# A change to a kernel

A Trainium2 kernel in raw Bass. Each change is traced through the code before it is run; then its result is given, and at the end why.

## The inputs

The reference program's inputs, by name, type and shape:

~~~text
r_uid: int32 [1024]
r_mid: int32 [1024]
r_cat: int32 [1024]
r_historical_mid: int32 [1024, 200]
r_historical_cat: int32 [1024, 200]
r_mask: int32 [1024, 200]
L0_rec_user_table: float32 [100000, 64]
L0_rec_mat_table: float32 [1000000, 64]
L0_rec_cat_table: float32 [1000, 64]
L0_rec_lau_w1: float32 [512, 256]
L0_rec_lau_b1: float32 [256]
L0_rec_lau_w2: float32 [256, 128]
L0_rec_lau_b2: float32 [128]
L0_rec_lau_w3: float32 [128, 1]
L0_rec_lau_b3: float32 [1]
L0_rec_bn0_g: float32 [448]
L0_rec_bn0_b: float32 [448]
L0_rec_mlp_w1: float32 [448, 512]
L0_rec_mlp_b1: float32 [512]
L0_rec_bn1_g: float32 [512]
L0_rec_bn1_b: float32 [512]
L0_rec_mlp_w2: float32 [512, 256]
L0_rec_mlp_b2: float32 [256]
L0_rec_bn2_g: float32 [256]
L0_rec_bn2_b: float32 [256]
L0_rec_mlp_w3: float32 [256, 2]
L0_rec_mlp_b3: float32 [2]
~~~

## The kernel

This version passes the check below. Parts that the changes do not touch are left out, as marked.

~~~python
from contextlib import ExitStack
import concourse.bass as bass
from concourse import mybir
F32 = mybir.dt.float32
I32 = mybir.dt.int32
F16 = mybir.dt.float16
BF16 = mybir.dt.bfloat16
ALU = mybir.AluOpType
ACT = mybir.ActivationFunctionType
AX = mybir.AxisListType
P = 128
B, T, E = 1024, 200, 64
F = 2 * E
GB = 16
U = P // GB
J = T // U
G = B // GB
RING = 4
NP = 2 * T
H1, H2 = 256, 128
C1 = H1 // P
WR = 4
PAIRS = GB // 2
K = 13
QUAD = 4
QUADS = [(j, min(QUAD, K - j)) for j in range(0, K, QUAD)]
CAT_AT = {1 + n: (j // QUAD, j, min(2, K - j)) for n, j in enumerate(range(0, K, 2))}
QUAD_AT = {2 * i: i for i in range(len(QUADS))}
PLAIN = [(j, min(QUAD, J - j)) for j in range(K, J, QUAD)]
TR_AT = {4: [QUADS[0], PLAIN[0]], 5: [QUADS[1], PLAIN[1]], 6: PLAIN[2:], 7: QUADS[2:3]}
TR_LAST = QUADS[3]
SUM_FROM = 6
SUM_KEPT = 9
TR_ORDER = [chunk for q in sorted(TR_AT) for chunk in TR_AT[q]] + [TR_LAST]
NCH = len(TR_ORDER)
BT = B // P
M1, M2, NO = 512, 256, 2
DX = 7 * E
EPS = 1e-5
NCAT = 1000
NC = -(-NCAT // P)
BIG = 2.0 ** 31
HALF = 512
def build(nc, ins, out):
    with ExitStack() as ctx:
        def sb(name, shape, dt=F32):
            return ctx.enter_context(nc.sbuf_tensor(name, shape, dt))
        def sem(name):
            return ctx.enter_context(nc.semaphore(name))
# ... lines 50 to 66 left out
        xT = sb("xT", [P, 4, B])
# ... lines 68 to 108 left out
        gb0 = sb("gb0", [P, 2, 4])
        gb1 = sb("gb1", [P, 3, M1 // P])
        gb2 = sb("gb2", [P, 3, M2 // P])
        b3m = sb("b3m", [P, NO])
        st = sb("st", [P, 4, 2, 6])
        mv = sb("mv", [P, 4, 2])
        bs = sb("bs", [P, 7, 4])
# ... lines 116 to 123 left out
        w1m = mlpw[:, 0:4 * M1].rearrange("p (c n) -> p c n", c=4)
        w2m = mlpw[:, 4 * M1:4 * M1 + (M1 // P) * M2].rearrange("p (c n) -> p c n", n=M2)
        y1 = h2w[:, 0:4 * B].rearrange("p (c n) -> p c n", c=4)
        y2 = histT[:, :, :, :].rearrange("p a b n -> p (a b n)")[:, 0:2 * B].rearrange("p (c n) -> p c n", c=2)
        ps = [ctx.enter_context(nc.psum_tensor(f"ps{i}", [P, 512], F32)) for i in range(8)]
# ... lines 129 to 144 left out
        mlp_ready = sem("mlp_ready")
# ... lines 146 to 154 left out
        tr_out = sem("tr_out")
        catf_ready = sem("catf_ready")
        row_done = sem("row_done")
        row_out = sem("row_out")
        onehot_ready = sem("onehot_ready")
        cat_done = sem("cat_done")
        cat_out = sem("cat_out")
# ... lines 162 to 164 left out
        h1_ready = sem("h1_ready")
        h1_split = sem("h1_split")
        l2_done = sem("l2_done")
        h2_ready = sem("h2_ready")
# ... lines 169 to 173 left out
        mx_ready = sem("mx_ready")
        mxt_done = sem("mxt_done")
        gm_ready = sem("gm_ready")
        gmx_ready = sem("gmx_ready")
        nmx_done = sem("nmx_done")
        nmx_ready = sem("nmx_ready")
        exp_done = sem("exp_done")
        rsb_ready = sem("rsb_ready")
        rden_ready = sem("rden_ready")
        pr_ready = sem("pr_ready")
        wsum_ready = sem("wsum_ready")
        sums_out = sem("sums_out")
        bn_dve = sem("bn_dve")
        mlp_pe = sem("mlp_pe")
        mlp_act = sem("mlp_act")
        out_ready = sem("out_ready")
        var_ready = sem("var_ready")
        root_ready = sem("root_ready")
        stored = sem("stored")
        setup_dve_chain = sem("dve_chain")
        mid_v = ins["r_historical_mid"].rearrange("b (u j) -> (b u) j", u=U)
        cat_v = ins["r_historical_cat"].rearrange("b (u j) -> (b u) j", u=U)
        mask_v = ins["r_mask"].rearrange("(g b) (u j) -> (b u) g j", g=G, u=U)
        def columns(half, q):
            return half.rearrange("p (j b u) -> p b j u", j=J, u=U)[:, 2 * q:2 * q + 2, :, :]
        NCAT2 = len(CAT_AT)
        NG = 2 * J - K
        NWD = 6
        NMD = 15
        block = ctx.enter_context(nc.Block())
        @block.sync
        def _(sp):
            for k, n in enumerate(("r_mid", "r_cat", "r_uid")):
                sp.dma_start(cidx[:, k, :], ins[n].rearrange("(p k) -> p k", k=BT)).then_inc(cidx_ready, 16)
            for s in range(RING):
                sp.dma_start(idx[:, s, 0, :], mid_v[s * P:(s + 1) * P, :]).then_inc(idx_ready[s], 16)
                sp.dma_start(idx[:, s, 1, :], cat_v[s * P:(s + 1) * P, :]).then_inc(idx_ready[s], 16)
            sp.dma_start(w1[:, :, :], w["lau_w1"].rearrange("(c p) n -> p c n", p=P)).then_inc(weights_ready, 16)
            sp.dma_start(w2[:, :, :], w["lau_w2"].rearrange("(c p) n -> p c n", p=P)).then_inc(weights_ready, 16)
            sp.dma_start(w3[:, :], w["lau_w3"]).then_inc(weights_ready, 16)
            sp.dma_start(b1v, w["lau_b1"].rearrange("(c p) -> p c", p=P), allow_slow_non_contiguous=True).then_inc(weights_ready, 16)
            sp.dma_start(b2v, w["lau_b2"].rearrange("(p a) -> p a", a=1)).then_inc(weights_ready, 16)
            sp.dma_start(b3v, w["lau_b3"].rearrange("(a n) -> a n", a=1).broadcast_to([P, 1])).then_inc(weights_ready, 16)
            full = NCAT // P * P
            sp.dma_start(tabf[:, 0:NC - 1, :], w["cat_table"][0:full, :].rearrange("(c p) e -> p c e", p=P)).then_inc(table_ready, 16)
            sp.dma_start(tabf[0:NCAT - full, NC - 1, :], w["cat_table"][full:NCAT, :]).then_inc(table_ready, 16)
            sp.dma_start(mraw, mask_v).then_inc(mask_ready, 16)
            sp.dma_start(w3m[:, :, :], w["mlp_w3"].rearrange("(c p) n -> p c n", p=P)).then_inc(mlp_ready, 16)
            for k, n in enumerate(("bn0_g", "bn0_b")):
                sp.dma_start(gb0[0:E, k, 0:1], w[n][0:E].rearrange("(p a) -> p a", a=1)).then_inc(mlp_ready, 16)
                sp.dma_start(gb0[:, k, 1:4], w[n][E:DX].rearrange("(c p) -> p c", p=P), allow_slow_non_contiguous=True).then_inc(mlp_ready, 16)
            for k, n in enumerate(("bn1_g", "bn1_b", "mlp_b1")):
                sp.dma_start(gb1[:, k, :], w[n].rearrange("(c p) -> p c", p=P), allow_slow_non_contiguous=True).then_inc(mlp_ready, 16)
            for k, n in enumerate(("bn2_g", "bn2_b", "mlp_b2")):
                sp.dma_start(gb2[:, k, :], w[n].rearrange("(c p) -> p c", p=P), allow_slow_non_contiguous=True).then_inc(mlp_ready, 16)
            sp.dma_start(b3m[:, :], w["mlp_b3"].rearrange("(a n) -> a n", a=1).broadcast_to([P, NO])).then_inc(mlp_ready, 16)
            with sp.Fori(1, G // RING) as it:
                for s in range(RING):
                    sp.wait_ge(gathered[s], it * (NG * 16))
                    sp.sem_inc(load_begun, 1)
                    sp.wait_ge(catf_ready, it * RING + (s - RING + 1))
                    row = it * (RING * P) + s * P
                    sp.dma_start(idx[:, s, 0, :], mid_v[bass.ds(row, P), :]).then_inc(idx_ready[s], 16)
                    sp.dma_start(idx[:, s, 1, :], cat_v[bass.ds(row, P), :]).then_inc(idx_ready[s], 16)
            sp.wait_ge(cat_done, G * NCAT2)
            sp.dma_start(w1m[0:E, 0, :], w["mlp_w1"][0:E, :]).then_inc(mlp_ready, 16)
            sp.dma_start(w1m[:, 1:4, :], w["mlp_w1"][E:DX, :].rearrange("(c p) n -> p c n", p=P)).then_inc(mlp_ready, 16)
            sp.dma_start(w2m[:, :, :], w["mlp_w2"].rearrange("(c p) n -> p c n", p=P)).then_inc(mlp_ready, 16)
            sp.wait_ge(out_ready, 1)
            sp.dma_start(out.rearrange("(p k) n -> p k n", k=BT), outs[:, :, :]).then_inc(stored, 16)
            sp.wait_ge(stored, 16)
        @block.gpsimd
        def _(pool):
            def gather(dst, table, col, done):
                nc.gpsimd.indirect_dma_start(out=dst, out_offset=None, in_=table,
                                             in_offset=bass.IndirectOffsetOnAxis(ap=col, axis=0)).then_inc(done, 16)
            nc.gpsimd.memset(onesP[:, :], 1.0).then_inc(consts0, 1)
            nc.gpsimd.memset(neg1[:, :], -1.0).then_inc(consts0, 1)
            nc.gpsimd.iota(cati[:, :], pattern=[[P, NC]], base=0, channel_multiplier=1).then_inc(consts, 1)
            pool.wait_ge(cidx_ready, 48)
            for k in range(BT):
                gather(curg[:, k, 0:E], w["mat_table"], cidx[:, 0, k:k + 1], cur_ready)
                gather(curg[:, k, E:F], w["cat_table"], cidx[:, 1, k:k + 1], cur_ready)
                gather(userg[:, k, :], w["user_table"], cidx[:, 2, k:k + 1], cur_ready)
            pool.wait_ge(consts0, 2)
            nc.gpsimd.affine_select(out=ident[:, :], in_=onesP[:, :], compare_op=ALU.is_equal, fill=0.0, base=0,
                                    pattern=[[-1, P]], channel_multiplier=1).then_inc(consts0, 1)
            sv = same[:, :].rearrange("p (b u) -> p b u", u=U)
            ov = onesP[:, :].rearrange("p (b u) -> p b u", u=U)
            nc.gpsimd.affine_select(out=sv, in_=ov, compare_op=ALU.is_ge, fill=0.0, base=0,
                                    pattern=[[-U, GB], [0, U]], channel_multiplier=1).then_inc(consts0, 1)
            nc.gpsimd.affine_select(out=blk[:, :], in_=onesP[:, 0:GB], compare_op=ALU.is_ge, fill=0.0, base=0,
                                    pattern=[[-U, GB]], channel_multiplier=1).then_inc(consts0, 1)
            pool.wait_ge(consts0, 5)
            nc.gpsimd.affine_select(out=sv, in_=sv, compare_op=ALU.is_ge, fill=0.0, base=U - 1,
                                    pattern=[[U, GB], [0, U]], channel_multiplier=-1).then_inc(consts, 1)
            nc.gpsimd.affine_select(out=blk[:, :], in_=blk[:, :], compare_op=ALU.is_ge, fill=0.0, base=U - 1,
                                    pattern=[[U, GB]], channel_multiplier=-1).then_inc(consts, 1)
            with pool.Fori(0, G // RING) as it:
                for s in range(RING):
                    pool.wait_ge(idx_ready[s], it * 32 + 32)
                    pool.wait_ge(hist_free, it * RING + (s + 1))
                    pool.sem_inc(gather_begun, 1)
                    for j in range(J):
                        gather(hist[s][:, j, 0:E], w["mat_table"], idx[:, s, 0, j:j + 1], gathered[s])
                        if j >= K:
                            gather(hist[s][:, j, E:F], w["cat_table"], idx[:, s, 1, j:j + 1], gathered[s])
        @block.tensor
        def _(pe):
# ... lines 283 to 294 left out
            pe.wait_ge(consts, 3)
            mm(ps[5][:, 64:64 + G], same[:, :], cnt[:, :], start=True, stop=True).then_inc(setup_pe, 1)
            pe.wait_ge(setup_dve, 2)
            for c in range(C1):
# ... lines 299 to 303 left out
            def transpose_chunk(it, s, chunk):
                g = it * RING + s
                k = TR_ORDER.index(chunk)
                n = g * NCH + k
                if k == 0:
                    pe.wait_ge(gathered[s], it * (NG * 16) + NG * 16)
                if not (type(n) is int and n < 2):
                    pe.wait_ge(tr_out, n - 1)
                j0, nj = chunk
                if j0 < K:
                    pe.wait_ge(cat_out, g * NCAT2 + (j0 + nj + 1) // 2)
                for j in range(nj):
                    t = nc.tensor.transpose(tr_ps[(s * NCH + k) % 2][:, j * P:(j + 1) * P], hist[s][:, j0 + j, :], ident[:, :])
                t.then_inc(tr_done, 1)
            def spread_categories(g, i):
                if i == 0:
                    pe.wait_ge(catf_ready, g + 1)
                n = g * len(QUADS) + i
                if not (type(n) is int and n < 1):
                    pe.wait_ge(row_out, n)
                j0, nj = QUADS[i]
                for j in range(nj):
                    t = mm(row_ps[:, j * P:(j + 1) * P], catf[:, j0 + j:j0 + j + 1].broadcast_to([P, P]), identh[:, :],
                           start=True, stop=True)
                t.then_inc(row_done, 1)
            def category_rows(g, s, q, between):
                i, j0, nj = CAT_AT[q]
                n = g * NCAT2 + j0 // 2
                pe.wait_ge(onehot_ready, g * len(QUADS) + (i + 1))
                if not (type(n) is int and n < 1):
                    pe.wait_ge(cat_out, n)
                slot = (s * len(QUADS) + i) % 2
                for j in range(nj):
# ... lines 337 to 343 left out
            def layer2(n, q, at, between):
                pe.wait_ge(h1_split, n * 2 + 2)
                if not (type(n) is int and n < 1):
                    pe.wait_ge(h2_ready, n)
                for c in range(C1):
                    for wp, hp in ((0, 0), (0, 1), (1, 0)):
                        t = mm(l2_ps[:, 0:NP], w2p[:, c, wp, :], h1T[:, q % 2, c, hp, :], start=(c + wp + hp == 0),
                               stop=(c * wp == 1))
                    if c == 0:
                        between(at)
                t.then_inc(l2_done, 1)
                between(at)
            def scores(b, bs_):
                pe.wait_ge(h2_split, b * PAIRS + PAIRS)
                if not (type(b) is int and b < 1):
                    pe.wait_ge(sums_out, b)
                for j in range(J):
                    for part in range(2):
                        t = mm(s_ps[:, 3 * j:3 * j + 3], h2T[:, bs_ % 2, part, j * P:(j + 1) * P], w3p[:, :],
                               start=(part == 0), stop=(part == 1))
                t.then_inc(l3_done, 1)
            def sum_tile(g, s, j):
                if j == 0:
                    pe.wait_ge(wsum_ready, g - 1)
                t = mm(sum_ps, hist[(s + 2) % RING][:, j, :], wsum[:, j, :, :].rearrange("p k b -> p (k b)"),
                       start=(j == 0), stop=(j == J - 1), skip_group_check=True)
                if j == J - 1:
                    pe.wait_ge(rsb_ready, g - 1)
                    mm(den_ps, onesP[:, :], rsb[:, :], start=True, stop=True, skip_group_check=True).then_inc(hist_free, 1)
            def step(it, s, tr, main, back):
                g = it * RING + s
                tiles = list(range(J))
                def between(q, n=1):
                    if back and q >= SUM_FROM and (n > 1 or len(tiles) > SUM_KEPT):
                        for j in tiles[:n]:
                            sum_tile(g, s, j)
                        del tiles[:n]
                for q in range(PAIRS):
                    if tr and q in QUAD_AT:
                        spread_categories(g, QUAD_AT[q])
                    if main:
                        n = (g - 1) * PAIRS + q
                        if q == 0:
                            pe.wait_ge(tr_out, g * NCH)
                        pe.wait_ge(weff_ready, n + 1)
                        for c in range(C1):
                            if not (type(n) is int and n < 1):
                                pe.wait_ge(h1_ready, n * 2 + (c - 1))
                            for r in range(2):
                                t = mm(l1_ps[c][:, r * T:(r + 1) * T], weff[:, q % WR, r, c * P:(c + 1) * P],
                                       histT[:, (s + 1) % 2, 2 * q + r, :], start=True, stop=True)
                                if r == 0:
                                    between(q)
                            t.then_inc(l1_done, 1)
                            between(q)
                    if q == 0 and back:
                        layer2((g - 1) * PAIRS - 1, PAIRS - 1, q, between)
                    if tr and q == PAIRS - 1:
                        for chunk in TR_AT[q]:
                            transpose_chunk(it, s, chunk)
                        category_rows(g, s, q, between)
                    if q > 0 and main:
                        layer2((g - 1) * PAIRS + q - 1, q - 1, q, between)
                    if back and q == 2:
                        scores(g - 2, s)
                    if tr and q in CAT_AT and q < PAIRS - 1:
                        category_rows(g, s, q, between)
                    if back and q == 3:
                        pe.wait_ge(mx_ready, g - 1)
                        nc.tensor.transpose(mx_ps, mx[:, :], ident[:, :]).then_inc(mxt_done, 1)
                    if back and q == 4:
                        pe.wait_ge(gmx_ready, g - 1)
                        mm(nmx_ps, gmx[0:1, :], neg1[:, :], start=True, stop=True).then_inc(nmx_done, 1)
                    if tr and q in TR_AT and q < PAIRS - 1:
                        for chunk in TR_AT[q]:
                            transpose_chunk(it, s, chunk)
                    if q == PAIRS - 1:
                        between(q, 2)
                        if tr:
                            transpose_chunk(it, s, TR_LAST)
                        between(q, J)
            for s in range(RING):
                step(0, s, True, s >= 1, s >= 2)
            with pe.Fori(1, G // RING) as it:
                for s in range(RING):
                    step(it, s, True, True, True)
            step(G // RING, 0, False, True, True)
            step(G // RING, 1, False, False, True)
            pe.wait_ge(mlp_ready, NMD * 16)
            pe.wait_ge(bn_dve, 1)
            for c in range(4):
                for h in range(2):
                    for k in range(4):
                        kp = E if k == 0 else P
                        t = mm(ps[2 * c + h][:, :], w1m[0:kp, k, c * P:(c + 1) * P], xT[0:kp, k, h * HALF:(h + 1) * HALF],
                               start=(k == 0), stop=(k == 3))
                    t.then_inc(mlp_pe, 1)
            pe.wait_ge(bn_dve, 2)
            for c in range(2):
                for h in range(2):
                    for k in range(4):
                        t = mm(ps[2 * c + h][:, :], w2m[:, k, c * P:(c + 1) * P], y1[:, k, h * HALF:(h + 1) * HALF],
                               start=(k == 0), stop=(k == 3))
                    t.then_inc(mlp_pe, 1)
            pe.wait_ge(bn_dve, 3)
            yv = y2.rearrange("p c (b k) -> p c k b", k=BT)
            for k in range(BT):
                for c in range(2):
                    t = mm(ps[4][:, k * NO:(k + 1) * NO], yv[:, c, k, :], w3m[:, c, :], start=(c == 0), stop=(c == 1))
            t.then_inc(mlp_pe, 1)
        @block.scalar
        def _(act):
            def step(it, s, tr, main, back):
                g = it * RING + s
                ms = (s - 1) % RING
                for q in range(PAIRS):
                    if tr and q in QUAD_AT:
                        row_copy(g, QUAD_AT[q])
                    if main:
                        n = (g - 1) * PAIRS + q
                        if q == 0:
                            act.wait_ge(cur_out, g)
                        if not (type(n) is int and n < 2):
                            act.wait_ge(l2_done, n - 1)
                        for c in range(C1):
                            act.wait_ge(l1_done, n * 2 + (c + 1))
                            if not (type(n) is int and n < 1):
                                act.wait_ge(h1_split, n * 2 + (c - 1))
                            for dst in (h1f[:, c, :], h1T[:, q % 2, c, 0, :]):
                                for r in range(2):
                                    a = nc.scalar.activation(dst[:, r * T:(r + 1) * T],
                                                             l1_ps[c][:, r * T:(r + 1) * T], ACT.Tanh,
                                                             bias=cb_s[:, ms, c, 2 * q + r:2 * q + r + 1], scale=0.5)
                            a.then_inc(h1_ready, 1)
                    if q == 0 and back:
                        tanh2((g - 1) * PAIRS - 1, s, PAIRS - 1)
                    if back and q == 5:
                        act.wait_ge(nmx_ready, g - 1)
                        nc.scalar.activation(ex[:, :], scm[:, :], ACT.Exp, bias=nmx[:, :],
                                             accum_out=rs[:, :]).then_inc(exp_done, 1)
                    if q > 0 and main:
                        if q == 1 and back and not (type(g) is int and g < 3):
                            act.wait_ge(l3_done, g - 2)
                        tanh2((g - 1) * PAIRS + q - 1, s + 1, q - 1)
            def row_copy(g, i):
                n = g * len(QUADS) + i
                nj = QUADS[i][1]
                act.wait_ge(row_done, n + 1)
                if not (type(n) is int and n < 1):
                    act.wait_ge(onehot_ready, n)
                nc.scalar.activation(catrow[:, 0:nj * P], row_ps[:, 0:nj * P], ACT.Identity).then_inc(row_out, 1)
            def tanh2(n, hs, q):
                act.wait_ge(l2_done, n + 1)
                if not (type(n) is int and n < 2):
                    act.wait_ge(h2_split, n - 1)
                nc.scalar.activation(h2f[:, q % 2, :], l2_ps[:, 0:NP], ACT.Tanh, bias=b2f, scale=0.5)
                nc.scalar.activation(columns(h2T[:, hs % 2, 0, :], q), l2_ps[:, 0:NP].rearrange("p (b j u) -> p b j u", b=2, u=U),
                                     ACT.Tanh, bias=b2f, scale=0.5).then_inc(h2_ready, 1)
            act.wait_ge(setup_dve, 3)
            for s in range(RING):
                step(0, s, True, s >= 1, s >= 2)
            with act.Fori(1, G // RING) as it:
                for s in range(RING):
                    step(it, s, True, True, True)
            step(G // RING, 0, False, True, True)
            step(G // RING, 1, False, False, True)
            def root(which, n):
                act.wait_ge(var_ready, which + 1)
                nc.scalar.activation(bs[:, 5, 0:n], bs[:, 4, 0:n], ACT.Sqrt).then_inc(root_ready, 1)
            act.wait_ge(mlp_ready, NMD * 16)
            root(0, 4)
            for c in range(4):
                for h in range(2):
                    act.wait_ge(mlp_pe, 2 * c + h + 1)
                    nc.scalar.activation(y1[:, c, h * HALF:(h + 1) * HALF], ps[2 * c + h][:, :], ACT.Identity,
                                         bias=gb1[:, 2, c:c + 1]).then_inc(mlp_act, 1)
            root(1, 4)
            for c in range(2):
                for h in range(2):
                    act.wait_ge(mlp_pe, 8 + 2 * c + h + 1)
                    nc.scalar.activation(y2[:, c, h * HALF:(h + 1) * HALF], ps[2 * c + h][:, :], ACT.Identity,
                                         bias=gb2[:, 2, c:c + 1]).then_inc(mlp_act, 1)
            root(2, 2)
        @block.vector
        def _(dve):
            v = nc.vector
            chain = [0]
            order = setup_dve_chain
            def link(i):
                chain[0] += 1
                i.then_inc(order, 1)
                dve.wait_ge(order, chain[0])
            link(v.memset(table[:, NC - 1, :, :], 0.0))
            dve.wait_ge(table_ready, 32)
            for c0, c1, kp in ((0, NC - 1, P), (NC - 1, NC, NCAT - (NC - 1) * P)):
                rest = tabf[0:kp, c0:c1, :]
                for part in range(3):
                    link(v.tensor_copy(table[0:kp, c0:c1, part, :], rest))
                    if part < 2:
                        link(v.tensor_tensor(rest, rest, table[0:kp, c0:c1, part, :], ALU.subtract))
# ... lines 544 to 563 left out
            v.tensor_scalar(off[:, :, :], valid[:, :, :], -1.0, BIG, ALU.add, ALU.mult)
            v.tensor_reduce(cnt[:, :], maskf[:, :, :], AX.X, ALU.add).then_inc(setup_dve, 1)
            dve.wait_ge(setup_pe, 1)
            for h in range(2):
# ... lines 568 to 577 left out
            v.tensor_scalar(b3f, ps[5][:, 0:1], b3v, None, ALU.add)
            v.tensor_scalar(vec[:, 6:8], b1v, 0.5, None, ALU.mult).then_inc(order, 1)
            chain[0] += 1
            dve.wait_ge(order, chain[0])
            dve.wait_ge(setup_pe, 3)
            for c in range(C1):
                for h in range(2):
                    i = v.tensor_scalar(cbT[:, c, h * HALF:(h + 1) * HALF], ps[2 * c + h][:, :], 0.5, vec[:, 6 + c:7 + c],
                                        ALU.mult, ALU.add)
            i.then_inc(setup_dve, 1)
            dve.wait_ge(setup_dve, 3)
            two = [(nj + 1) // 2 for _, nj in QUADS]
            CAT_TAIL = {i: sum((two * 2)[len(two) + i - 1:len(two)]) for i in range(2)}
            def effective(n, cs, q):
                if not (type(n) is int and n < WR):
                    dve.wait_ge(l1_done, n * 2 - 2 * (WR - 1))
                for r in range(2):
                    i = v.scalar_tensor_tensor(weff[:, q % WR, r, :], w1[:, 3, :], cur_s[:, cs % RING, 2 * q + r:2 * q + r + 1],
                                               wbc[:, :], ALU.mult, ALU.add)
                i.then_inc(weff_ready, 1)
            def split(n, hs, q):
                dve.wait_ge(h2_ready, n + 1)
                v.tensor_tensor(columns(h2T[:, hs % 2, 1, :], q), h2f[:, q % 2, :].rearrange("p (b j u) -> p b j u", b=2, u=U),
                                columns(h2T[:, hs % 2, 0, :], q), ALU.subtract).then_inc(h2_split, 1)
            def split1(n, q):
                for c in range(C1):
                    dve.wait_ge(h1_ready, n * 2 + (c + 1))
                    v.tensor_tensor(h1T[:, q % 2, c, 1, :], h1f[:, c, :], h1T[:, q % 2, c, 0, :],
                                    ALU.subtract).then_inc(h1_split, 1)
            def step(it, s, tr, main, back):
                g = it * RING + s
                for q in range(PAIRS):
                    if tr and q == 0:
                        dve.wait_ge(idx_ready[s], it * 32 + 32)
                        if not (type(g) is int and g < 1):
                            dve.wait_ge(row_done, g * len(QUADS))
                        v.tensor_copy(catf[:, :], idx[:, s, 1, 0:K]).then_inc(catf_ready, 1)
                    if tr and q == 0:
                        if not type(it) is int:
                            dve.wait_ge(h1_ready, (g - RING + 1) * (2 * PAIRS))
                        v.tensor_scalar(cur_s[:, s, :], xT[:, 1, bass.ds(g * GB, GB)], 1.0, None, ALU.mult)
                        v.tensor_scalar(cb_s[:, s, :, :], cbT[:, :, bass.ds(g * GB, GB)], 1.0, None,
                                        ALU.mult).then_inc(cur_out, 1)
                        if type(it) is int and s == 0:
                            dve.wait_ge(cur_out, 1)
                            effective(0, 0, 0)
                            effective(1, 0, 1)
                    if main and q < PAIRS - 2:
                        effective((g - 1) * PAIRS + q + 2, s - 1, q + 2)
                    if main and q >= PAIRS - 2 and tr:
# ... lines 628 to 632 left out
                    if back and q == 4:
                        dve.wait_ge(mxt_done, g - 1)
                        v.tensor_reduce(gm[:, :], mx_ps.rearrange("p (b u) -> p b u", u=U), AX.X, ALU.max).then_inc(gm_ready, 1)
                        dve.wait_ge(gm_ready, g - 1)
                        v.tensor_copy(gmx[:, :].rearrange("p (b u) -> p b u", u=U),
                                      gm[:, :].unsqueeze(2).broadcast_to([1, GB, U])).then_inc(gmx_ready, 1)
                    if tr and q in QUAD_AT:
                        i = QUAD_AT[q]
                        n = g * len(QUADS) + i
                        slot, nj = (s * len(QUADS) + i) % 2, QUADS[i][1]
                        dve.wait_ge(row_out, n + 1)
                        if not (type(n) is int and n < 2):
                            dve.wait_ge(cat_done, g * NCAT2 + (2 * (i - 2) + 2 if i >= 2 else -CAT_TAIL[i]))
                        for c in range(NC):
                            h = v.tensor_scalar(onehot[:, slot, c, 0:nj * P], catrow[:, 0:nj * P], catid[:, c:c + 1], None,
# ... lines 648 to 654 left out
                    if back and q == 5:
                        dve.wait_ge(exp_done, g - 1)
                        v.tensor_scalar(rsb[:, :], blk[:, :], rs[:, 0:1], None, ALU.mult).then_inc(rsb_ready, 1)
                        v.tensor_tensor(pr[:, :], ex[:, :], maskf[:, bass.ds(g - 2, 1), :].rearrange("p a j -> p (a j)"),
                                        ALU.mult).then_inc(pr_ready, 1)
                        dve.wait_ge(pr_ready, g - 1)
                        v.tensor_tensor(wsum[:, :, 0, :], pr[:, :].unsqueeze(2).broadcast_to([P, J, GB]),
                                        blk[:, :].unsqueeze(1).broadcast_to([P, J, GB]), ALU.mult).then_inc(wsum_ready, 1)
                    if tr and q in CAT_AT:
                        i, j0, nj = CAT_AT[q]
                        dve.wait_ge(cat_done, g * NCAT2 + (j0 // 2 + 1))
                        if q == 1 and not type(it) is int:
                            dve.wait_ge(hist_free, g + 1)
                        v.tensor_reduce(hist[s][:, j0:j0 + nj, E:F],
                                        cat_ps[:, 0:nj * 3 * E].rearrange("p (j s e) -> p j e s", j=nj, s=3), AX.X,
                                        ALU.add).then_inc(cat_out, 1)
                    if back and q == 4:
                        dve.wait_ge(nmx_done, g - 1)
# ... lines 673 to 686 left out
                    if back and q == 2:
                        m = g - 2
                        dve.wait_ge(l3_done, g - 1)
                        v.tensor_reduce(s3[:, :], s_ps.rearrange("p (j w) -> p j w", w=3), AX.X, ALU.add).then_inc(parts_added, 1)
                        dve.wait_ge(parts_added, g - 1)
                        v.scalar_tensor_tensor(sc[:, :], s3[:, :], b3f, valid[:, bass.ds(m, 1), :].rearrange("p a j -> p (a j)"),
                                               ALU.add, ALU.mult).then_inc(biased, 1)
                        dve.wait_ge(biased, g - 1)
                        v.tensor_tensor(scm[:, :], sc[:, :], off[:, bass.ds(m, 1), :].rearrange("p a j -> p (a j)"),
                                        ALU.add).then_inc(masked, 1)
                        dve.wait_ge(masked, g - 1)
                        v.tensor_reduce(mx[:, :], scm[:, :], AX.X, ALU.max).then_inc(mx_ready, 1)
            def sums_copy(m):
                dve.wait_ge(hist_free, RING + m + 1)
                v.reciprocal(rden[:, :], den_ps).then_inc(rden_ready, 1)
                v.tensor_scalar(xT[:, 3, bass.ds(m * GB, GB)], sum_ps[:, GB:2 * GB], 1.0, None, ALU.mult)
                dve.wait_ge(rden_ready, m + 1)
                v.tensor_tensor(xT[:, 2, bass.ds(m * GB, GB)], sum_ps[:, 0:GB], rden[:, :], ALU.mult).then_inc(sums_out, 1)
            def copy_chunk(g, s, chunk):
                k = TR_ORDER.index(chunk)
                dve.wait_ge(tr_done, g * NCH + (k + 1))
                if k == 0 and not (type(g) is int and g < 2):
                    dve.wait_ge(l1_done, (g - 1) * (2 * PAIRS))
                j0, nj = chunk
                dst = histT[:, s % 2, :, :].rearrange("p b (j u) -> p j b u", u=U)[:, j0:j0 + nj, :, :]
                src = tr_ps[(s * NCH + k) % 2][:, 0:nj * P].rearrange("p (j b u) -> p j b u", j=nj, u=U)
                v.tensor_copy(dst, src).then_inc(tr_out, 1)
            for s in range(RING):
                step(0, s, True, s >= 1, s >= 2)
            with dve.Fori(1, G // RING) as it:
                for s in range(RING):
                    step(it, s, True, True, True)
            step(G // RING, 0, False, True, True)
            step(G // RING, 1, False, False, True)
            sums_copy(G - 1)
            dve.wait_ge(sums_out, G)
            def norm_scale(which, x, parts, gb):
                n = len(parts)
                link(v.memset(mv[:, :, :], 1.0))
                for c, kp in enumerate(parts):
                    for h in range(2):
                        i = v.bn_stats(st[0:kp, c, h, :], x[0:kp, c, h * HALF:(h + 1) * HALF])
                link(i)
                for c, kp in enumerate(parts):
                    i = v.bn_aggr(mv[0:kp, c, :], st[0:kp, c, :, :].rearrange("p h s -> p (h s)"))
                link(i)
                v.tensor_scalar(bs[:, 4, 0:n], mv[:, 0:n, 1], EPS, None, ALU.add).then_inc(var_ready, 1)
                dve.wait_ge(root_ready, which + 1)
                link(v.reciprocal(bs[:, 0, 0:n], bs[:, 5, 0:n]))
                link(v.tensor_tensor(bs[:, 6, 0:n], bs[:, 0, 0:n], bs[:, 0, 0:n], ALU.mult))
                link(v.tensor_tensor(bs[:, 6, 0:n], bs[:, 6, 0:n], bs[:, 4, 0:n], ALU.mult))
                link(v.tensor_scalar(bs[:, 6, 0:n], bs[:, 6, 0:n], -0.5, 1.5, ALU.mult, ALU.add))
                link(v.tensor_tensor(bs[:, 0, 0:n], bs[:, 0, 0:n], bs[:, 6, 0:n], ALU.mult))
                link(v.tensor_tensor(bs[:, 1, 0:n], bs[:, 0, 0:n], gb[:, 0, 0:n], ALU.mult))
                link(v.tensor_tensor(bs[:, 2, 0:n], mv[:, 0:n, 0], bs[:, 1, 0:n], ALU.mult))
                link(v.tensor_tensor(bs[:, 3, 0:n], gb[:, 1, 0:n], bs[:, 2, 0:n], ALU.subtract))
            dve.wait_ge(mlp_ready, NMD * 16)
            link(v.memset(gb0[E:P, :, 0:1], 1.0))
            norm_scale(0, xT, [E, P, P, P], gb0)
            for c, kp in enumerate([E, P, P, P]):
                i = v.tensor_scalar(xT[0:kp, c, :], xT[0:kp, c, :], bs[0:kp, 1, c:c + 1], bs[0:kp, 3, c:c + 1],
                                    ALU.mult, ALU.add)
            i.then_inc(bn_dve, 1)
            for which, (y, n, got, gb) in enumerate(((y1, 4, 8, gb1), (y2, 2, 12, gb2)), 1):
                dve.wait_ge(mlp_act, got)
                norm_scale(which, y, [P] * n, gb)
                for c in range(n):
                    i = v.tensor_scalar(y[:, c, :], y[:, c, :], bs[:, 1, c:c + 1], bs[:, 3, c:c + 1], ALU.mult, ALU.add)
                link(i)
                for c in range(n):
                    i = v.scalar_tensor_tensor(y[:, c, :], y[:, c, :], 0.1, y[:, c, :], ALU.mult, ALU.max)
                i.then_inc(bn_dve, 1)
            dve.wait_ge(mlp_pe, 13)
            v.tensor_tensor(outs[:, :, :], ps[4][:, 0:BT * NO].rearrange("p (k n) -> p k n", n=NO),
                            b3m[:, :].unsqueeze(1).broadcast_to([P, BT, NO]), ALU.add).then_inc(out_ready, 1)
_INS=["r_uid","r_mid","r_cat","r_historical_mid","r_historical_cat","r_mask"]+["L0_rec_"+x for x in "user_table mat_table cat_table lau_w1 lau_b1 lau_w2 lau_b2 lau_w3 lau_b3 bn0_g bn0_b mlp_w1 mlp_b1 bn1_g bn1_b mlp_w2 mlp_b2 bn2_g bn2_b mlp_w3 mlp_b3".split()]
def kernel(**inputs):
    import numpy as _np
    import concourse.bacc as _bacc
    from concourse import mybir as _mybir
    from concourse.bass_utils import run_bass_kernel_spmd as _run
    nc = _bacc.Bacc("TRN2", target_bir_lowering=False, num_devices=1)
    arrays, aps = {}, {}
    for name in _INS:
        a = _np.ascontiguousarray(inputs[name])
        arrays[f"in_{name}_dram"] = a
        aps[name]=nc.dram_tensor(f"in_{name}_dram", a.shape, _mybir.dt.from_np(a.dtype), kind="ExternalInput").ap()
    out = nc.dram_tensor("out_0_dram", (1024,2), _mybir.dt.float32, kind="ExternalOutput").ap()
# ... lines 775 to 778 left out
~~~

## The check

Each version is built for the chip and then run in the instruction-level simulator with its race detector on. The run must end, and the outputs must be finite and agree with the reference within bounds. A version can fail by a data race, a semaphore race, a deadlock, NaN or inf, wrong values, a read of memory that it has not written, or a refusal by the build. The simulator fills memory that was never written with NaN and refuses most reads of bytes that still belong to an earlier tile.

## Change 1, to the kernel above

~~~diff
--- before.py
+++ after.py
@@ -21,7 +21,7 @@
 C1 = H1 // P
 WR = 4
 PAIRS = GB // 2
-K = 13
+K = 14
 QUAD = 4
 QUADS = [(j, min(QUAD, K - j)) for j in range(0, K, QUAD)]
 CAT_AT = {1 + n: (j // QUAD, j, min(2, K - j)) for n, j in enumerate(range(0, K, 2))}
@@ -183,9 +183,12 @@
         pr_ready = sem("pr_ready")
         wsum_ready = sem("wsum_ready")
         sums_out = sem("sums_out")
-        bn_dve = sem("bn_dve")
+        x_ready = sem("x_ready")
+        y1_ready = sem("y1_ready")
+        y2_ready = sem("y2_ready")
         mlp_pe = sem("mlp_pe")
         mlp_act = sem("mlp_act")
+        logits_done = sem("logits_done")
         out_ready = sem("out_ready")
         var_ready = sem("var_ready")
         root_ready = sem("root_ready")
@@ -370,6 +373,15 @@
                 if j == J - 1:
                     pe.wait_ge(rsb_ready, g - 1)
                     mm(den_ps, onesP[:, :], rsb[:, :], start=True, stop=True, skip_group_check=True).then_inc(hist_free, 1)
+            def mlp1(i, k):
+                c, h = divmod(i, 2)
+                kp = E if k == 0 else P
+                return mm(ps[i][:, :], w1m[0:kp, k, c * P:(c + 1) * P], xT[0:kp, k, h * HALF:(h + 1) * HALF],
+                          start=(k == 0), stop=(k == 3), skip_group_check=True)
+            def mlp1_early(banks):
+                for i in banks:
+                    for k in (0, 1):
+                        mlp1(i, k)
             def step(it, s, tr, main, back):
                 g = it * RING + s
                 tiles = list(range(J))
@@ -398,6 +410,21 @@
                             between(q)
                     if q == 0 and back:
                         layer2((g - 1) * PAIRS - 1, PAIRS - 1, q, between)
+                    if not main and q == 1:
+                        pe.wait_ge(mlp_ready, NMD * 16)
+                        pe.wait_ge(x_ready, 2)
+                        pe.wait_ge(h1_ready, G * 2 * PAIRS)
+                        pe.wait_ge(tr_out, G * NCH)
+                        pe.wait_ge(row_out, G * len(QUADS))
+                        pe.wait_ge(cat_out, G * NCAT2)
+                        mlp1_early([0, 1])
+                    if not main and q == 3:
+                        mlp1_early([3])
+                    if not main and q == 4:
+                        mlp1_early([4])
+                    if not main and q == 5:
+                        pe.wait_ge(h2_ready, G * PAIRS)
+                        mlp1_early([6, 7, 2])
                     if tr and q == PAIRS - 1:
                         for chunk in TR_AT[q]:
                             transpose_chunk(it, s, chunk)
@@ -429,34 +456,40 @@
                     step(it, s, True, True, True)
             step(G // RING, 0, False, True, True)
             step(G // RING, 1, False, False, True)
-            pe.wait_ge(mlp_ready, NMD * 16)
-            pe.wait_ge(bn_dve, 1)
-            for c in range(4):
-                for h in range(2):
-                    for k in range(4):
-                        kp = E if k == 0 else P
-                        t = mm(ps[2 * c + h][:, :], w1m[0:kp, k, c * P:(c + 1) * P], xT[0:kp, k, h * HALF:(h + 1) * HALF],
-                               start=(k == 0), stop=(k == 3))
-                    t.then_inc(mlp_pe, 1)
-            pe.wait_ge(bn_dve, 2)
-            for c in range(2):
-                for h in range(2):
-                    for k in range(4):
-                        t = mm(ps[2 * c + h][:, :], w2m[:, k, c * P:(c + 1) * P], y1[:, k, h * HALF:(h + 1) * HALF],
-                               start=(k == 0), stop=(k == 3))
-                    t.then_inc(mlp_pe, 1)
-            pe.wait_ge(bn_dve, 3)
+            pe.wait_ge(sums_out, G)
+            mlp1_early([5])
+            pe.wait_ge(x_ready, 3)
+            for i in range(2 * M1 // P):
+                for k in (2, 3):
+                    t = mlp1(i, k)
+                t.then_inc(mlp_pe, 1)
+            for k in range(M1 // P):
+                pe.wait_ge(y1_ready, k + 1)
+                for i in range(2 * M2 // P):
+                    c, h = divmod(i, 2)
+                    t = mm(ps[i][:, :], w2m[:, k, c * P:(c + 1) * P], y1[:, k, h * HALF:(h + 1) * HALF],
+                           start=(k == 0), stop=(k == 3), skip_group_check=True)
+                    if k == M1 // P - 1:
+                        t.then_inc(mlp_pe, 1)
+            pe.wait_ge(y2_ready, 1)
             yv = y2.rearrange("p c (b k) -> p c k b", k=BT)
             for k in range(BT):
                 for c in range(2):
                     t = mm(ps[4][:, k * NO:(k + 1) * NO], yv[:, c, k, :], w3m[:, c, :], start=(c == 0), stop=(c == 1))
-            t.then_inc(mlp_pe, 1)
+            t.then_inc(logits_done, 1)
         @block.scalar
         def _(act):
+            def root(which, c0, c1):
+                act.wait_ge(var_ready, which + 1)
+                nc.scalar.activation(bs[:, 5, c0:c1], bs[:, 4, c0:c1], ACT.Sqrt).then_inc(root_ready, 1)
             def step(it, s, tr, main, back):
                 g = it * RING + s
                 ms = (s - 1) % RING
                 for q in range(PAIRS):
+                    if not tr and main and q == 4:
+                        root(0, 0, 1)
+                    if not tr and main and q == 6:
+                        root(1, 1, 2)
                     if tr and q in QUAD_AT:
                         row_copy(g, QUAD_AT[q])
                     if main:
@@ -507,23 +540,19 @@
                     step(it, s, True, True, True)
             step(G // RING, 0, False, True, True)
             step(G // RING, 1, False, False, True)
-            def root(which, n):
-                act.wait_ge(var_ready, which + 1)
-                nc.scalar.activation(bs[:, 5, 0:n], bs[:, 4, 0:n], ACT.Sqrt).then_inc(root_ready, 1)
-            act.wait_ge(mlp_ready, NMD * 16)
-            root(0, 4)
-            for c in range(4):
-                for h in range(2):
-                    act.wait_ge(mlp_pe, 2 * c + h + 1)
-                    nc.scalar.activation(y1[:, c, h * HALF:(h + 1) * HALF], ps[2 * c + h][:, :], ACT.Identity,
-                                         bias=gb1[:, 2, c:c + 1]).then_inc(mlp_act, 1)
-            root(1, 4)
-            for c in range(2):
-                for h in range(2):
-                    act.wait_ge(mlp_pe, 8 + 2 * c + h + 1)
-                    nc.scalar.activation(y2[:, c, h * HALF:(h + 1) * HALF], ps[2 * c + h][:, :], ACT.Identity,
-                                         bias=gb2[:, 2, c:c + 1]).then_inc(mlp_act, 1)
-            root(2, 2)
+            def move_out(first, n, y, gb):
+                for i in range(first, first + n):
+                    c, h = divmod(i, 2)
+                    act.wait_ge(mlp_pe, i + 1 + (0 if y is y1 else 2 * M1 // P))
+                    nc.scalar.activation(y[:, c, h * HALF:(h + 1) * HALF], ps[i][:, :], ACT.Identity,
+                                         bias=gb[:, 2, c:c + 1]).then_inc(mlp_act, 1)
+            root(2, 2, 4)
+            move_out(0, 4, y1, gb1)
+            root(3, 0, 2)
+            move_out(4, 4, y1, gb1)
+            root(4, 2, 4)
+            move_out(0, 4, y2, gb2)
+            root(5, 0, 2)
         @block.vector
         def _(dve):
             v = nc.vector
@@ -599,6 +628,33 @@
                 dve.wait_ge(h2_ready, n + 1)
                 v.tensor_tensor(columns(h2T[:, hs % 2, 1, :], q), h2f[:, q % 2, :].rearrange("p (b j u) -> p b j u", b=2, u=U),
                                 columns(h2T[:, hs % 2, 0, :], q), ALU.subtract).then_inc(h2_split, 1)
+            def norm(which, x, c0, c1, gb, moved=None, kp=P):
+                for c in range(c0, c1):
+                    for h in range(2):
+                        if moved is not None:
+                            dve.wait_ge(mlp_act, moved + 2 * (c - c0) + h + 1)
+                        i = v.bn_stats(st[0:kp, c, h, :], x[0:kp, c, h * HALF:(h + 1) * HALF])
+                link(i)
+                for c in range(c0, c1):
+                    i = v.bn_aggr(mv[0:kp, c, :], st[0:kp, c, :, :].rearrange("p h s -> p (h s)"))
+                link(i)
+                v.tensor_scalar(bs[:, 4, c0:c1], mv[:, c0:c1, 1], EPS, None, ALU.add).then_inc(var_ready, 1)
+                dve.wait_ge(root_ready, which + 1)
+                link(v.reciprocal(bs[:, 0, c0:c1], bs[:, 5, c0:c1]))
+                link(v.tensor_tensor(bs[:, 6, c0:c1], bs[:, 0, c0:c1], bs[:, 0, c0:c1], ALU.mult))
+                link(v.tensor_tensor(bs[:, 6, c0:c1], bs[:, 6, c0:c1], bs[:, 4, c0:c1], ALU.mult))
+                link(v.tensor_scalar(bs[:, 6, c0:c1], bs[:, 6, c0:c1], -0.5, 1.5, ALU.mult, ALU.add))
+                link(v.tensor_tensor(bs[:, 0, c0:c1], bs[:, 0, c0:c1], bs[:, 6, c0:c1], ALU.mult))
+                link(v.tensor_tensor(bs[:, 1, c0:c1], bs[:, 0, c0:c1], gb[:, 0, c0:c1], ALU.mult))
+                link(v.tensor_tensor(bs[:, 2, c0:c1], mv[:, c0:c1, 0], bs[:, 1, c0:c1], ALU.mult))
+                link(v.tensor_tensor(bs[:, 3, c0:c1], gb[:, 1, c0:c1], bs[:, 2, c0:c1], ALU.subtract))
+            def apply_norm(x, c0, c1, kp):
+                for c in range(c0, c1):
+                    i = v.tensor_scalar(x[0:kp, c, :], x[0:kp, c, :], bs[0:kp, 1, c:c + 1], bs[0:kp, 3, c:c + 1],
+                                        ALU.mult, ALU.add)
+                return i
+            def leaky(y, c):
+                return v.scalar_tensor_tensor(y[:, c, :], y[:, c, :], 0.1, y[:, c, :], ALU.mult, ALU.max)
             def split1(n, q):
                 for c in range(C1):
                     dve.wait_ge(h1_ready, n * 2 + (c + 1))
@@ -607,6 +663,15 @@
             def step(it, s, tr, main, back):
                 g = it * RING + s
                 for q in range(PAIRS):
+                    if not tr and main and q == 3:
+                        dve.wait_ge(mlp_ready, NMD * 16)
+                        v.memset(mv[:, :, :], 1.0)
+                        link(v.memset(gb0[E:P, :, 0:1], 1.0))
+                        norm(0, xT, 0, 1, gb0, kp=E)
+                        apply_norm(xT, 0, 1, E).then_inc(x_ready, 1)
+                    if not tr and main and q == 5:
+                        norm(1, xT, 1, 2, gb0)
+                        apply_norm(xT, 1, 2, P).then_inc(x_ready, 1)
                     if tr and q == 0:
                         dve.wait_ge(idx_ready[s], it * 32 + 32)
                         if not (type(g) is int and g < 1):
@@ -720,43 +785,18 @@
             step(G // RING, 1, False, False, True)
             sums_copy(G - 1)
             dve.wait_ge(sums_out, G)
-            def norm_scale(which, x, parts, gb):
-                n = len(parts)
-                link(v.memset(mv[:, :, :], 1.0))
-                for c, kp in enumerate(parts):
-                    for h in range(2):
-                        i = v.bn_stats(st[0:kp, c, h, :], x[0:kp, c, h * HALF:(h + 1) * HALF])
-                link(i)
-                for c, kp in enumerate(parts):
-                    i = v.bn_aggr(mv[0:kp, c, :], st[0:kp, c, :, :].rearrange("p h s -> p (h s)"))
-                link(i)
-                v.tensor_scalar(bs[:, 4, 0:n], mv[:, 0:n, 1], EPS, None, ALU.add).then_inc(var_ready, 1)
-                dve.wait_ge(root_ready, which + 1)
-                link(v.reciprocal(bs[:, 0, 0:n], bs[:, 5, 0:n]))
-                link(v.tensor_tensor(bs[:, 6, 0:n], bs[:, 0, 0:n], bs[:, 0, 0:n], ALU.mult))
-                link(v.tensor_tensor(bs[:, 6, 0:n], bs[:, 6, 0:n], bs[:, 4, 0:n], ALU.mult))
-                link(v.tensor_scalar(bs[:, 6, 0:n], bs[:, 6, 0:n], -0.5, 1.5, ALU.mult, ALU.add))
-                link(v.tensor_tensor(bs[:, 0, 0:n], bs[:, 0, 0:n], bs[:, 6, 0:n], ALU.mult))
-                link(v.tensor_tensor(bs[:, 1, 0:n], bs[:, 0, 0:n], gb[:, 0, 0:n], ALU.mult))
-                link(v.tensor_tensor(bs[:, 2, 0:n], mv[:, 0:n, 0], bs[:, 1, 0:n], ALU.mult))
-                link(v.tensor_tensor(bs[:, 3, 0:n], gb[:, 1, 0:n], bs[:, 2, 0:n], ALU.subtract))
-            dve.wait_ge(mlp_ready, NMD * 16)
-            link(v.memset(gb0[E:P, :, 0:1], 1.0))
-            norm_scale(0, xT, [E, P, P, P], gb0)
-            for c, kp in enumerate([E, P, P, P]):
-                i = v.tensor_scalar(xT[0:kp, c, :], xT[0:kp, c, :], bs[0:kp, 1, c:c + 1], bs[0:kp, 3, c:c + 1],
-                                    ALU.mult, ALU.add)
-            i.then_inc(bn_dve, 1)
-            for which, (y, n, got, gb) in enumerate(((y1, 4, 8, gb1), (y2, 2, 12, gb2)), 1):
-                dve.wait_ge(mlp_act, got)
-                norm_scale(which, y, [P] * n, gb)
-                for c in range(n):
-                    i = v.tensor_scalar(y[:, c, :], y[:, c, :], bs[:, 1, c:c + 1], bs[:, 3, c:c + 1], ALU.mult, ALU.add)
-                link(i)
-                for c in range(n):
-                    i = v.scalar_tensor_tensor(y[:, c, :], y[:, c, :], 0.1, y[:, c, :], ALU.mult, ALU.max)
-                i.then_inc(bn_dve, 1)
-            dve.wait_ge(mlp_pe, 13)
+            norm(2, xT, 2, 4, gb0)
+            apply_norm(xT, 2, 4, P).then_inc(x_ready, 1)
+            for which, c0 in ((3, 0), (4, 2)):
+                norm(which, y1, c0, c0 + 2, gb1, c0 * 2)
+                for c in range(c0, c0 + 2):
+                    link(apply_norm(y1, c, c + 1, P))
+                    leaky(y1, c).then_inc(y1_ready, 1)
+            norm(5, y2, 0, 2, gb2, 2 * M1 // P)
+            link(apply_norm(y2, 0, 2, P))
+            leaky(y2, 0)
+            leaky(y2, 1).then_inc(y2_ready, 1)
+            dve.wait_ge(logits_done, 1)
             v.tensor_tensor(outs[:, :, :], ps[4][:, 0:BT * NO].rearrange("p (k n) -> p k n", n=NO),
                             b3m[:, :].unsqueeze(1).broadcast_to([P, BT, NO]), ALU.add).then_inc(out_ready, 1)
 _INS=["r_uid","r_mid","r_cat","r_historical_mid","r_historical_cat","r_mask"]+["L0_rec_"+x for x in "user_table mat_table cat_table lau_w1 lau_b1 lau_w2 lau_b2 lau_w3 lau_b3 bn0_g bn0_b mlp_w1 mlp_b1 bn1_g bn1_b mlp_w2 mlp_b2 bn2_g bn2_b mlp_w3 mlp_b3".split()]
~~~

### Trace

1. The hunks, in the diff's order.
- `K = 13` becomes 14. This touches QUADS, CAT_AT, PLAIN, TR_ORDER, NG, catf's use and the gathers.
- `bn_dve` is split into `x_ready`, `y1_ready` and `y2_ready`, and `logits_done` is added.
- PE gains `mlp1` and `mlp1_early`, writing `ps[i]` from w1m and xT.
- PE `step` gains four blocks under `if not main and q == 1/3/4/5`, with waits on mlp_ready, x_ready, h1_ready, tr_out, row_out, cat_out and h2_ready.
- The PE tail finishes chunks 2 and 3 of layer 1, then runs layer 2 with k outermost, waiting on y1_ready.
- ACT: `root` moves up with a column range, is called in `step` under `not tr and main`, and the tail uses `move_out`.
- DVE: `norm`, `apply_norm` and `leaky` are defined early. `step` gains blocks under `not tr and main` at q 3 and 5, and the tail is rewritten.

2. K = 14. With U = 128 // 16 = 8, J = 25. QUADS = (0,4), (4,4), (8,4), (12,2); only the last width changes. CAT_AT has j = 0, 2, ..., 12, so seven entries at q = 1..7, as before; NCAT2 stays 7. PLAIN = (14,4), (18,4), (22,3), three chunks, and TR_ORDER holds 4 + 3 = 7, so NCH stays 7. Together they cover 0..24 once.

3. Does any count still assume 13? NG = 50 - 14 = 36. Pool issues 25 mat gathers plus 11 cat gathers (`if j >= K`), which is 36. The TR_LAST wait is `g * NCAT2 + (12 + 2 + 1) // 2`, or 7 per group, which CAT_AT[7] = (3, 12, 2) supplies. Column 13's category half is now written by the reduce with nj = 2, reading 2*3*64 = 384 columns of cat_ps, the width other pairs already use. `two` is [2,2,2,1] for both values, so CAT_TAIL holds. The shapes of catf and catrow are in the part left out; catrow already carries 4*P columns. Growth is tiny. Closed for the printed lines.

4. mlp_ready. NMD is 15. SP issues w3m (1), gb0 (4), gb1 (3), gb2 (3) and b3m (1), which is 12, or 192. The other three are w1m twice and w2m, issued after `sp.wait_ge(cat_done, G * NCAT2)`. G = 1024 // 16 = 64, so that wait needs 448. Reaching 240 on mlp_ready therefore requires every category pair of every group to be done.

5. When do the new PE blocks run? The guard is `if not main and q == 1`. The callers of PE's `step(it, s, tr, main, back)` are:
- `step(0, s, True, s >= 1, s >= 2)` for s = 0..3,
- `step(it, s, True, True, True)` in the loop,
- `step(G // RING, 0, False, True, True)`,
- `step(G // RING, 1, False, False, True)`.
The last has main False, the evident target. The question is whether another call does. At s = 0 of the prologue, `s >= 1` is False, so main is False there too, with tr True. The guard does not test tr. The block is therefore emitted in the very first step as well.

6. That first step on PE, by hand. At q = 0, `tr and q in QUAD_AT` gives `spread_categories(0, 0)`: wait catf_ready 1, four matmuls, row_done 1. main and back are False, so nothing else is issued at q = 0 (0 is in neither CAT_AT nor TR_AT). At q = 1 the new block comes before the CAT_AT call, and its first instruction is `pe.wait_ge(mlp_ready, NMD * 16)`, a wait for 240.

7. Can anything else carry mlp_ready to 240? SP first enters its loop, whose trip 1 waits `gathered[s]` and `catf_ready, it * RING + (s - RING + 1)`, then reaches cat_done 448. The cat work of group 0 is issued by PE in `category_rows(g, s, q, between)`, first called at q = 1 after the blocked wait. Some of that function's lines are left out, so the exact increment of cat_done is unseen. The cycle does not need it, though: the next PE wait is `x_ready, 2`, incremented only by DVE at `not tr and main`, q 3 and 5, in `step(G // RING, 0, ...)`.

8. Does DVE get there without PE? DVE's group 0 copies catf, builds cur_s and cb_s, and prepares weff 0 and 1. It then takes quad 0 after row_out 1, which ACT supplies from row_done 1. At q = 1 it waits `cat_done, g * NCAT2 + (j0 // 2 + 1)` = 1. Later waits on tr_done, h1_ready and h2_ready also need PE matmuls that come after the block. DVE cannot reach group 64. Likewise `h1_ready, G * 2 * PAIRS` = 1024 and `tr_out, G * NCH` = 448 in the same block are impossible in step 0. PE waits on DVE and DVE waits on PE. The Trainium architecture page states that each engine has its own instruction stream and synchronizes through semaphores, so nothing later in PE's stream can pass the wait to release it.

9. ACT and DVE guards for comparison: `if not tr and main` is true only for `step(G // RING, 0, False, True, True)`. Those blocks are emitted once, and var_ready 1 and 2 pair with roots 0 and 1. No doubling there.

10. Could a race be met before the stall? What runs before it is setup, quad 0 and the first gathers. The changed lines there are only the K values; the gathers write disjoint columns, and the category half of columns 0..13 has had no DVE write yet. None found.

11. Remaining places, briefly. Tail waits: var_ready reaches 6 with roots 0..5 in matching order on DVE and ACT. move_out on y2 waits mlp_pe 9..12, and layer 1 gives 8 and layer 2 gives 4. mlp_act thresholds are 1..4, 5..8 and 9..12, matching `moved` 0, 4 and 8. Layer 2 at k = 0 overwrites ps[0..3] after y1_ready 1, which follows mlp_act 4, so these banks were moved out. y1_ready reaches 4. Closed. The early matmuls set first_mm on their whole bank, and bank assignments are in lines left out, so whether banks 3, 4, 6 and 7 are idle in the last step cannot be settled; the stall comes long before.

12. Weighing: the new operands are ordinary fp32 SBUF reads into PSUM, with `skip_group_check` already used in passing calls, so a build refusal is unlikely. The stuck wait in step 0 holds on every schedule and precedes all tail questions. The forecast is a deadlock: PE stops at mlp_ready in its first step, while SP, DVE and then ACT and Pool wait on PE's work.

Verdict before the run: it deadlocks (chance of passing: 3 in 100).

### Result

The version deadlocked.

~~~text
DeadlockException: Deadlock detected!
simulate(): machine quiescent with 16 timeline(s) still parked — deadlock:
  core 0 I-252: parked on SemWait { wait: SyncWait { sync_type: semaphore, id: 108, ant_name: Some("hist_free"), wait_mode: sem_ge_reg, wait_value: None, wait_reg: Some("Pool_tmp_249") }, receive_overhead_ns: 8 }
  core 0 I-4349: parked on SemWait { wait: SyncWait { sync_type: semaphore, id: 124, ant_name: Some("row_done"), wait_mode: sem_ge_imm, wait_value: Some(2), wait_reg: None }, receive_overhead_ns: 4 }
  core 0 I-6082: parked on SemWait { wait: SyncWait { sync_type: semaphore, id: 127, ant_name: Some("cat_done"), wait_mode: sem_ge_imm, wait_value: Some(1), wait_reg: None }, receive_overhead_ns: 7 }
  core 0 I-743: parked on SemWait { wait: SyncWait { sync_type: semaphore, id: 112, ant_name: Some("mlp_ready"), wait_mode: sem_ge_imm, wait_value: Some(240), wait_reg: None }, receive_overhead_ns: 12 }
[cut]
~~~

## Trying a fix

Steps 5 to 8 found it: PE parks at mlp_ready 240 in prologue step 0, leaving row_done at 1 (wait 2) and cat_done short of 1. The cut message also shows hist_free parked. All four `not main` guards need `not tr`.

~~~diff
--- before.py
+++ after.py
@@ -411,5 +411,5 @@
                     if q == 0 and back:
                         layer2((g - 1) * PAIRS - 1, PAIRS - 1, q, between)
-                    if not main and q == 1:
+                    if not tr and not main and q == 1:
                         pe.wait_ge(mlp_ready, NMD * 16)
                         pe.wait_ge(x_ready, 2)
@@ -419,9 +419,9 @@
                         pe.wait_ge(cat_out, G * NCAT2)
                         mlp1_early([0, 1])
-                    if not main and q == 3:
+                    if not tr and not main and q == 3:
                         mlp1_early([3])
-                    if not main and q == 4:
+                    if not tr and not main and q == 4:
                         mlp1_early([4])
-                    if not main and q == 5:
+                    if not tr and not main and q == 5:
                         pe.wait_ge(h2_ready, G * PAIRS)
                         mlp1_early([6, 7, 2])
~~~

Only `step(G // RING, 1, False, False, True)` now emits the early matmuls. There h1_ready can reach 1024 and x_ready 2, and the ACT roots at q 4 and 6 need nothing that DVE has yet to issue. The risk is the unseen bank map: `mlp1_early([3])` or a later bank may share PSUM with scores or sums, giving a race or cleared partial sums. The printed counts favour a pass. Chance of passing: 80 in 100.

The patched version passed the check.

The pass confirms that the `tr` test lets the early matmuls run in the last step and that the counts and banks met there satisfied the check. It cures the fault, with no wait added and nothing of the change given up. The hunks at q 3, 4 and 5 were not tested alone, and the patched version was not run on a chip. The bank map named as a risk rests on left-out lines. The try's "Only" holds among the `step` calls: PE's tail also issues early matmuls, with `mlp1_early([5])` after its wait on sums_out.

## Why change 1 failed

A wait can be met only if none of the increments it needs depends on work later in the waiting engine's own stream. The rule comes from the code and from the Trainium architecture page, which gives each engine its own instruction stream, synchronized only through semaphores, so a chip would hang as well. Before the change, PE's wait on mlp_ready stood after all of its `step` calls.

The trace in hindsight. The forecast was right. Step 5 decided it by listing the callers, and steps 6 to 8 closed the cycle.

Step 7 is false where it calls x_ready "incremented only by DVE at `not tr and main`, q 3 and 5": DVE's tail also has `apply_norm(xT, 2, 4, P).then_inc(x_ready, 1)`, three increments in all. The two that the wait for 2 needs are those named.

Steps 3, 7 and 11 touched left-out lines (the shapes, the cat_done increment, the bank assignments) and said so. Step 11's doubt about idle banks was not reached by the first run. The patched version keeps those early matmuls in the last step, and the check accepted them there.

To carry over. When code meant for the last call of a shared step function is guarded by a flag, evaluate that flag for every call, the first prologue call included. Then check that each wait in the block can be met without work later in the same engine's stream.
